# A change to a kernel

A Trainium2 kernel in raw Bass. Each change is traced through the code before it is run; then its result is given, and at the end why.

## The kernel

This version passes the check below. Parts that the changes do not touch are left out, as marked.

~~~python
from contextlib import ExitStack
import numpy as np
import concourse.bass as bass
from concourse import mybir
F32 = mybir.dt.float32
I32 = mybir.dt.int32
BF16 = mybir.dt.bfloat16
F16 = mybir.dt.float16
F32R = mybir.dt.float32r
ALU = mybir.AluOpType
ACT = mybir.ActivationFunctionType
AXX = mybir.AxisListType.X
P = 128
EVENTS = [
    "order_in", "order_psum", "order_known", "sort_counts_in", "sort_tri_in", "sort_tri_psum", "sort_starts",
    "pool_consts", "zeroed", "w_staged", "split_done", "parts1", "parts2", "parts3", "parts4", "dst_used", "same_in", "b2_o",
    "wrel_psum", "wrel_sb", "wvec_psum", "wvec_sb", "tri_in", "tri_psum", "end_ready", "root_t", "root_vt", "root_o",
    "root_used", "cnt_sqrt_in", "cnt_sqrt", "deg_in", "deg_sqrt", "c1_v", "c1_t", "c1_vt", "c1_h", "c1_relu", "c1_o",
    "c1_used", "lp_v", "lp_t", "lp_vt", "lp_o", "lp_used", "log_in", "log_sqrt", "log_rat", "log_ln", "lp_n2",
    "lp_tanh", "agg_n2", "agg_n",
] + [f"ln_in{i}" for i in range(4)] + [f"ln_out{i}" for i in range(4)] \
  + [f"tab{i}" for i in range(5)] + ["strad_in", "strad_out", "strad_used", "out_ready"]
def build_gnn(nc, x, src, dst, attr, type230, type90, weight, w0a, b0a, w0b, b0b, root0,
              w1a, b1a, w1b, b1b, relw, loopw, relemb, Ws, Wa, bases, comp, out):
    N, C = x.shape
    E = src.shape[0]
    HID = w0a.shape[1]
    CC = C * C
# ... lines 29 to 32 left out
    TILES = E // P
    CH = 25
    NCH = TILES // CH
    S = 5
    IT = NCH // S
    assert CH * NCH == TILES and S * IT == NCH
    NQ, NJ = 125, 100
    assert NQ * NJ == N
    PAIRS = [(2 * j, min(2, CH - 2 * j)) for j in range((CH + 1) // 2)]
    NPR = len(PAIRS)
    QUADS = [(4 * i, min(4, CH - 4 * i)) for i in range((CH + 3) // 4)]
    NQD = len(QUADS)
    RH = R2 // 2
    assert 2 * RH == R2 and RH <= P
    NF = NJ * C
    BLK = [(8 * C * b, min(8 * C, NF - 8 * C * b)) for b in range((NF + 8 * C - 1) // (8 * C))]
    CW = [17, 16, 16, 17, 32]
    GW = [32, 16, 16, 16, 17]
    GA = [32, 16, 16, 17, 17]
    CI = [16, 0, 0, 17, 16]
    PK = [0, 11, 11, 5, 5]
    NPK = max(PK)
    BK, JR = 4, NJ // 4
    JC = C * JR
    PW = [0, C, C, C, C + 1]
    PCOL = [(w * JR + 1) // 2 * 2 for w in PW]
    GRP = [(0, 3), (3, 3), (6, 3), (9, 2)]
    RGRP = [[], [], [], [(0, 3), (3, 2)], [(0, 3), (3, 2)]]
    NPG = [len(g) for g in RGRP]
    NGR = len(GRP)
    HALF = [(0, 12), (12, CH - 12)]
    NCOL = NPK
    PRIOR = [3, 3, 2, 2, 5]
    PICKED = [1, 2, 3, 4]
    RPK = PK[3]
    assert PK[4] == RPK and 3 * (C + 1) * JR <= 1600
    LOADS = [3, 2, 2, 1, 2]
    NAT = (CH + 7) // 8
    GROUPS = [[(slice(k, CH, 8), len(range(k, CH, 8))) for k in range(8)], None, None] + [
        [(slice(CH - PK[l] + t, CH - PK[l] + t + n), n) for t, n in RGRP[l]] + [(slice(t, t + n), n) for t, n in QUADS] for l in (3, 4)]
    BANKS = [[(2 * (k % 2), 2) for k in range(8)], None, None, [(0, 3), (4, 2)] + [(4 * (i % 2), 4) for i in range(6)] + [(3, 1)],
             [(0, 3), (3, 2), (5, 2), (0, 2), (2, 2), (4, 2), (6, 2), (3, 2), (7, 1)]]
    MATS = [0, 3, 4]
    SB = [25, 25, 25, 25, 15]
    SP_BLOCKS = [[(r, min(SB[l], NJ - r)) for r in range(0, NJ, SB[l])] for l in range(5)]
    CURV, MIN_NORM, BALL_EPS, EPS, LN_EPS = 0.01, 1e-10, 1e-5, 1e-6, 1e-5
    SC = float(np.sqrt(CURV))
    BIG = 1e38
    MAGIC = 1.5 * 2 ** 23
    def mat_base(l):
        return sum(NCH * len(GROUPS[k]) for k in MATS if k < l)
    MFREE = 16
    FLIPS = [1, 3, 4]
    def flip_rounds(l):
        cols = NCOL * NCH if l == 1 else TILES
        blocks = [(P * b, min(P, cols - P * b)) for b in range((cols + P - 1) // P)]
        return [blocks[r:r + 16] for r in range(0, len(blocks), 16)]
    def flip_base(l):
        return sum(len(flip_rounds(k)) for k in FLIPS if k < l)
    def ga_base(l):
        return 16 * IT * sum(CH - k for k in PK[:l])
    def hot_base(l):
        return NCH * (NGR * min(l - 1, 2) + max(l - 3, 0))
    def row_base(l):
        return 16 * IT * (min(l - 1, 2) + 2 * max(l - 3, 0))
    def ld_base(l):
        return 16 * IT * sum(LOADS[:l])
    with ExitStack() as ctx:
        def sb(name, shape, dt=F32):
            return ctx.enter_context(nc.sbuf_tensor(name, shape, dt))
        def sem(name):
            return ctx.enter_context(nc.semaphore(name))
        seg_dram = [nc.dram_tensor(f"running{l}", (E, CW[l]), F32, kind="Internal").ap() for l in range(5)]
        tab_dram = [nc.dram_tensor(f"table{l}", (N, GW[l]), F32, kind="Internal").ap() for l in range(5)]
        RECW = C + 5
        W_WGT, W_SRC, W_T2, W_T3, W_DST = range(C, C + 5)
        sorted_dram = nc.dram_tensor("sorted_edges", (E, RECW), F32, kind="Internal").ap()
        term_dram = nc.dram_tensor("edge_term", (E,), F32, kind="Internal").ap()
        code_dram = nc.dram_tensor("pick_codes", (NCH, NCOL * P), F16, kind="Internal").ap()
        type_dram = [nc.dram_tensor(f"edge_types{l}", (NCH, CH * P), BF16, kind="Internal").ap() for l in (3, 4)]
        cursor_dram = nc.dram_tensor("cursors", (N + P, 1), F32, kind="Internal").ap()
        wrel_dram = nc.dram_tensor("wrel", (C, R3, C), F32, kind="Internal").ap()
        PS = ctx.enter_context(nc.psum_tensor("PS", [P, 8, 512], F32))
        PSF = PS.rearrange("p b n -> p (b n)") if hasattr(PS, "rearrange") else PS[:].rearrange("p b n -> p (b n)")
# ... lines 117 to 135 left out
        same = sb("same", [P, TILES], BF16)
        late = sb("late", [P, max(2 * NF, TILES + 1)])
        dq = late[:, :].bitcast(BF16)[:, 0:TILES]
        dr = late[:, :].bitcast(BF16)[:, TILES + 1:2 * TILES + 1]
        LOOP = late[:, 0:NF]
        Z = late[:, NF:2 * NF]
# ... lines 142 to 144 left out
        hot = sb("hot", [P, 2 * CH * P], F32R)
        poneh = hot[:, 0:BK * NPK * P].rearrange("p (m n) -> p m n", m=BK)
        oneh = hot[:, :].rearrange("p (h n) -> p h n", h=2)
        tparts = sb("tparts", [P, 2, BK * PCOL[4]], F32R)
        negbank = sb("negbank", [P, BK])
        identh = sb("identh", [P, P], F16)
        unsorted = sb("unsorted", [1, 1], I32)
# ... lines 152 to 190 left out
        pdist = big1[:, 0:BK * NPK * P // 2].bitcast(BF16).rearrange("p (m n) -> p m n", m=BK)
        X = sb("X", [P, NF])
        BASE = sb("BASE", [P, NF])
        Y = sb("Y", [P, NF])
# ... lines 195 to 199 left out
        rsel = sb("rsel", [P, NCH * NPK], BF16)
# ... lines 201 to 204 left out
        chosen = big2[:, 0:6 * JC].rearrange("p (g t c r) -> p g t c r", g=2, t=3, r=JR)
# ... lines 206 to 219 left out
        gathered = [sem(f"gathered{s}") for s in range(S)]
# ... lines 221 to 237 left out
        poneh_ready = sem("poneh_ready")
        picks, picks_free = sem("picks"), sem("picks_free")
# ... lines 240 to 249 left out
        def e_view(a, k0):
            return a.rearrange("(p t) -> p t", p=P)[:, bass.ds(k0, CH)]
        def gatv(s, l):
            return (gat if l else gat0)[:, s, 0:CH * GA[l]].rearrange("p (t c) -> p t c", c=GA[l])
        def matv(l, j, n):
            K, b = CI[l], BANKS[l][j][0]
            if j < NPG[l]:
                return PS[:, b:b + n, 0:PW[l] * JR].rearrange("p t (c r) -> p t c r", r=JR)
            if l == 3:
                return PS[:, b:b + n, 0:C * K].rearrange("p t (o i) -> p t o i", i=K)
            return PSF[:, 512 * b:512 * b + n * CC].rearrange("p (t o i) -> p t o i", t=n, i=K)
        HOME = [0, 1, 0, 1, 2]
        def msgv(s, l):
            return msg[:, HOME[s], 0:CH * CW[l]].rearrange("p (t c) -> p t c", c=CW[l])
        def accv(s, l):
            return acc[:, HOME[s], 0:CW[l] * (CH + 1)].rearrange("p (c t) -> p t c", t=CH + 1)
        def maskv(s):
            return mask[:, HOME[s], :].rearrange("p (c t) -> p c t", t=CH + 1)
        def nodes(a, w=C):
            return a.rearrange("p (r c) -> p r c", c=w)
        def bc_c(a, w=C):
            return a.unsqueeze(2).to_broadcast([a.shape[0], a.shape[1], w])
        def bc_r(a, n):
            return a.unsqueeze(1).to_broadcast([a.shape[0], n, a.shape[1]])
# ... lines 274 to 278 left out
        def _(sp):
            def load_dst(of):
                for to, frm in ((big2[:, 0:TILES].bitcast(I32), of), (nxt[0:P - 1, :], of[1:P, 0:1]),
                                (nxt[P - 1:P, :], of[P - 1:P, TILES - 1:TILES])):
                    sp.dma_start(to, frm, allow_slow_non_contiguous=True).then_inc(dld, 16)
# ... lines 284 to 288 left out
            def w(to, of):
                sp.dma_start(to, of, allow_slow_non_contiguous=True).then_inc(wld, 16)
                n_w[0] += 1
# ... lines 292 to 314 left out
            with sp.If(resort):
# ... lines 316 to 320 left out
                for sweep in range(2):
                    sp.wait_ge(ev["sort_counts_in" if sweep == 0 else "sort_starts"], 1)
                    sp.dma_start(cursor_dram[0:N].rearrange("(q r) a -> q (r a)", q=NQ), cnt[0:NQ, :]).then_inc(cur_set, 16)
                    with sp.Fori(0, TILES) as t:
                        sp.wait_ge(tile_free, t + (TILES * sweep + 1))
                        sp.sem_inc(sp_steps, 1)
                        sp.dma_start(recd[:, :], dstt[:, bass.ds(t, 1)], allow_slow_non_contiguous=True).then_inc(dst_in[sweep], 16)
                        if sweep:
                            for i, (to, a) in enumerate(pieces):
# ... lines 330 to 338 left out
            def load(l, it, s):
# ... lines 340 to 353 left out
                with sp.Else():
                    for to, a, _ in edge_words:
                        sp.dma_start(to[:, s, :], e_view(a, k0)).then_inc(loaded[s], 16)
                    if l == 0:
                        sp.dma_start(att[:, s, :].rearrange("p (t c) -> p t c", c=C),
                                     attr.rearrange("(p t) c -> p t c", p=P)[:, bass.ds(k0, CH), :]).then_inc(loaded[s], 16)
                if l == 4:
                    sp.dma_start(term[:, s, :], e_view(term_dram, k0)).then_inc(loaded[s], 16)
            def store(l, it, s):
                k0 = it * (S * CH) + CH * s
                if l == 0:
                    sp.wait_ge(term_ready, it * S + (s + 2))
                    sp.dma_start(e_view(term_dram, k0), term[:, s, :]).then_inc(term_st[s], 16)
                sp.wait_ge(chunks_done, it * S + (NCH * l + s + 1 + S))
                sp.dma_start(seg_dram[l].rearrange("(p t) c -> p t c", p=P)[:, bass.ds(k0, CH), :],
                             msgv(s, l)).then_inc(stored[s], 16)
            LAG = 3
            def spread_rows(l, it, s):
                sp.wait_ge(rows_used, it * S + ((l - 1) * NCH + s + 1 + S - PRIOR[s]))
                if l >= 3:
                    c0 = (NPK - RPK) * P
                    sp.dma_start(rcodes[:, HOME[s], :],
                                 code_dram[bass.ds(it * S + s, 1), c0:c0 + RPK * P].rearrange("a n -> (a n)").partition_broadcast(P)
                                 ).then_inc(rows_in[s], 16)
                n = NCOL * P if l <= 2 else CH * P
                of = code_dram if l <= 2 else type_dram[l - 3]
                sp.dma_start((rows_h if l <= 2 else rows_b)[:, HOME[s], 0:n],
                             of[bass.ds(it * S + s, 1), :].rearrange("a n -> (a n)").partition_broadcast(P)
                             ).then_inc(rows_in[s], 16)
            def flip(l):
# ... lines 384 to 387 left out
                with sp.Else():
                    sp.dma_start(words, a.rearrange("(p t) -> p t", p=P)).then_inc(sld, 16)
                sp.wait_ge(flip_sb, flip_base(l) + len(flip_rounds(l)))
                to = (code_dram if l == 1 else type_dram[l - 3]).rearrange("k (t p) -> (k t) p", p=P)
                of = (flip_h if l == 1 else flip_b)
# ... lines 393 to 398 left out
            def table(i, of):
                sp.wait_ge(ev[f"tab{i}"], 1)
                sp.dma_start(tab_dram[i].rearrange("(q r) c -> q (r c)", q=NQ), of).then_inc(tab_st, 16)
            for l in range(5):
# ... lines 403 to 405 left out
                if l == 4:
                    for s in range(S):
                        sp.wait_ge(term_st[s], 16 * (IT + 1))
                for s in range(S):
                    load(l, 0, s)
# ... lines 411 to 436 left out
                if l:
                    spread_rows(l, IT - 1, S - 1)
                for s in range(S - LAG, S):
                    store(l, IT - 1, s)
            sp.wait_ge(ev["out_ready"], 1)
            sp.dma_start(out.rearrange("(q r) c -> q (r c)", q=NQ), X[0:NQ, :]).then_inc(out_st, 16)
            sp.wait_ge(out_st, 16)
            sp.wait_ge(tab_st, 16 * 5)
            for s in range(S):
                sp.wait_ge(stored[s], 16 * (5 * IT + 1))
        @block.gpsimd
        def _(pool):
# ... lines 449 to 451 left out
            pool.iota(negrel[:, :], [[-RH, 2]], base=0, channel_multiplier=-1, allow_small_or_imprecise_dtypes=True)
            pool.iota(negbank[:, :], [[-P, BK]], base=0, channel_multiplier=-1, allow_small_or_imprecise_dtypes=True)
            pool.drain()
            pool.affine_select(ident[:, :], ident[:, :], [[-1, P]], ALU.not_equal, 1.0, base=0, channel_multiplier=1)
# ... lines 456 to 467 left out
            with pool.If(resort):
                pool.sem_inc(tile_free, 1)
                for sweep in range(2):
                    with pool.Fori(0, TILES) as t:
# ... lines 472 to 474 left out
                        pool.indirect_dma_start(cur[:, :], None, cursor_dram[:, :],
                                                bass.IndirectOffsetOnAxis(ap=recd[:, :], axis=0)).then_inc(cur_in[sweep], 16)
                        pool.wait_ge(places, t + (TILES * sweep + 1))
                        pool.sem_inc(sort_tiles, 1)
                        pool.indirect_dma_start(cursor_dram[:, :], bass.IndirectOffsetOnAxis(ap=curi[:, :], axis=0),
                                                curn[:, :], None).then_inc(cur_out[sweep], 16)
                        if sweep:
                            for piece in rec_in:
                                pool.wait_ge(piece, t * 16 + 16)
                                pool.sem_inc(sort_tiles, 1)
                            pool.indirect_dma_start(sorted_dram[:, :], bass.IndirectOffsetOnAxis(ap=posi[:, :], axis=0),
                                                    rec[:, :], None).then_inc(rec_out, 16)
                            pool.wait_ge(rec_out, t * 16 + 16)
                        pool.wait_ge(cur_out[sweep], t * 16 + 16)
                        pool.sem_inc(tile_free, 1)
            with pool.Else():
                pool.sem_inc(sort_tiles, 1)
            for l in range(5):
                pool.wait_ge(tab_st, 16 * (l + 1))
                with pool.Fori(0, IT) as it:
                    for s in range(S):
                        pool.wait_ge(loaded[s], it * (16 * LOADS[l]) + (ld_base(l) + 16 * LOADS[l]))
                        pool.sem_inc(pool_chunks, 1)
                        g = gatv(s, l)
                        for j in range(CH - PK[l]):
                            pool.indirect_dma_start(g[:, j, 0:GW[l]], None, tab_dram[l][:, :],
                                                    bass.IndirectOffsetOnAxis(ap=idx[:, s, j:j + 1], axis=0)
                                                    ).then_inc(gathered[s], 16)
                for s in range(S):
                    pool.wait_ge(stored[s], 16 * (IT * (l + 1) + 1))
                pool.wait_ge(ev["end_ready"], 1)
                v = big1[:, 0:NJ * CW[l]].rearrange("p (r c) -> p r c", c=CW[l])
                for j in range(NJ):
                    pool.indirect_dma_start(v[:, j, :], None, seg_dram[l][:, :],
                                            bass.IndirectOffsetOnAxis(ap=endi[:, j:j + 1], axis=0)
                                            ).then_inc(node_rows, 16)
        @block.tensor
        def _(pe):
            def transposes(of, ready):
                for b, (c0, n) in enumerate(BLK):
                    last = pe.transpose(PS[0:n, 4 + b // 4, (b % 4) * P:(b % 4) * P + NQ],
                                        of[0:NQ, c0:c0 + n], ident[0:NQ, 0:NQ])
                last.then_inc(ready, 1)
            def node_product(kron, done, of=VT):
                for b, (c0, n) in enumerate(BLK):
                    last = pe.matmul(PSF[0:NQ, c0:c0 + n], of[0:n, b, :], kron[0:n, 0:n], start=True, stop=True)
                last.then_inc(done, 1)
            def straddle(l):
                pe.wait_ge(ev["strad_in"], l + 1)
                for b, (r0, n) in enumerate(SP_BLOCKS[l]):
                    last = pe.matmul(PS[0:NQ, b, 0:n * CW[l]], ohqL[:, :], big2[:, r0 * CW[l]:(r0 + n) * CW[l]],
                                     start=True, stop=True)
                last.then_inc(ev["strad_out"], 1)
# ... lines 528 to 561 left out
            def mats_wait(l, m, it, j):
                n, (b, w) = len(BANKS[l]), BANKS[l][j]
                ago = next(d for d in range(1, n + 1) if BANKS[l][j - d][0] < b + w and b < sum(BANKS[l][j - d]))
                pe.wait_ge(mats_free, it * (S * n) + (m + MFREE + j - ago + 1))
            NG0 = len(GROUPS[0])
            with pe.Fori(0, IT) as it:
                def turn_attributes(s):
                    pe.wait_ge(loaded[s], it * (16 * LOADS[0]) + 16 * LOADS[0])
                    for b in range(4):
                        n = min(8 * C, CH * C - 8 * C * b)
                        last = pe.transpose(PS[0:n, 6, b * P:b * P + P], att[:, s, 8 * C * b:8 * C * b + n], ident[:, :])
                    last.then_inc(at_psum, 1)
                for s in range(S):
# ... lines 575 to 578 left out
                    def hidden(k):
                        n = P * GROUPS[0][k][1]
                        pe.matmul(PS[:, 4 + k % 2, 0:n], w0blk[:, k, :], atT[:, 0:n], start=True, stop=True).then_inc(h_psum, 1)
# ... lines 582 to 585 left out
                    hidden(0)
                    for k, (tiles, n) in enumerate(GROUPS[0]):
                        if k + 1 < NG0:
                            hidden(k + 1)
# ... lines 590 to 608 left out
            pe.wait_ge(ev["tri_in"], 1)
            pe.matmul(PS[0:NQ, 6, 0:1], tri[0:NQ, 0:NQ], nsc[0:NQ, 0:1], start=True, stop=True).then_inc(ev["tri_psum"], 1)
            straddle(0)
            def flip(l):
                of, one = (flat_h, identh) if l == 1 else (flat_b, identb)
                pe.wait_ge(flat_ready, FLIPS.index(l) + 1)
                for r, blocks in enumerate(flip_rounds(l)):
                    if r:
                        pe.wait_ge(flip_sb, flip_base(l) + r)
                    for b, (c0, n) in enumerate(blocks):
                        last = pe.matmul(PS[0:n, 4 + b // 4, b % 4 * P:b % 4 * P + P], of[:, c0:c0 + n], one[:, :],
                                         start=True, stop=True)
                    last.then_inc(flip_psum, 1)
            def pick_pass(l):
                y = PICKED.index(l)
                pe.wait_ge(ev[f"parts{l}"], 1)
                with pe.Fori(0, IT) as it:
                    for s in range(S):
                        for i, (t0, n) in enumerate(GRP):
                            pe.wait_ge(poneh_ready, it * (S * NGR) + (NGR * (y * NCH + s) + i + 1))
                            back = i - 1 if i >= 2 else max(k for k in range(NGR) if k % 2 == i) + 1 - NGR
                            pe.wait_ge(picks_free, it * (S * NGR) + (NGR * (y * NCH + s) + NGR + back))
                            for u in range(n):
                                o = PS[:, 4 * (i % 2) + u, 0:JC]
                                c = slice((t0 + u) * P, (t0 + u) * P + P)
                                for m in range(BK):
                                    for k in range(2):
                                        last = pe.matmul(o, poneh[0:NQ, m, c], tparts[0:NQ, k, m * JC:m * JC + JC],
                                                         start=m == 0 and k == 0, stop=m == BK - 1 and k == 1)
                            last.then_inc(picks, 1)
            flip(1)
            pe.wait_ge(ev["strad_used"], 1)
            pick_pass(1)
            straddle(1)
            pe.wait_ge(ev["c1_v"], 1)
            transposes(Y, ev["c1_t"])
            pe.wait_ge(ev["c1_vt"], 1)
            pe.wait_ge(ev["strad_used"], 2)
            for q in range(NJ // 4):
                b, h = q // 2, q % 2
                n = BLK[b][1]
                last = pe.matmul(PS[:, q // 4, (q % 4) * P:(q % 4) * P + NQ],
                                 k_w1a[0:n, 4 * h:4 * h + 4, :].rearrange("p k o -> p (k o)"), VT[0:n, b, :],
# ... lines 652 to 669 left out
            def relation_pass(l):
                halves = 2 if l == 3 else 1
                K = RH if l == 3 else R3
# ... lines 673 to 675 left out
                parts = [(h, k) for h in range(halves) for k in range(2)]
                ng, pg, pc = len(GROUPS[l]), NPG[l], PCOL[l]
                pe.wait_ge(ev[f"parts{l}"], 1)
                with pe.Fori(0, IT) as it:
                    for s in range(S):
                        pe.wait_ge(poneh_ready, it * S + (hot_base(l) + s + 1))
                        for i, (t0, n) in enumerate(RGRP[l]):
                            mats_wait(l, c0 + ng * s, it, i)
                            for u in range(n):
                                o = PS[:, BANKS[l][i][0] + u, 0:pc]
                                c = slice((t0 + u) * P, (t0 + u) * P + P)
                                for m in range(BK):
                                    for k in range(2):
                                        last = pe.matmul(o, rhot[0:NQ, m, c], tparts[0:NQ, k, m * pc:m * pc + pc],
                                                         start=m == 0 and k == 0, stop=m == BK - 1 and k == 1)
                            last.then_inc(mats, 1)
                        for i, (t0, n) in enumerate(QUADS):
                            for b, (h0, _) in enumerate(HALF):
                                if t0 == h0:
                                    pe.wait_ge(oneh_ready, it * (S * 2) + (o0 + 2 * s + b + 1))
                            mats_wait(l, c0 + ng * s, it, pg + i)
                            for u in range(n):
                                b = BANKS[l][pg + i][0]
                                o = PS[:, b + u, 0:CC + C] if l == 3 else \
                                    PS[:, b + u // 2, (u % 2) * CC:(u % 2) * CC + CC]
                                for z, (h, k) in enumerate(parts):
                                    rhs = tab[0:K, k, h, :] if l == 3 else tab[0:K, k, :]
                                    last = pe.matmul(o, oneh[0:K, h, (t0 + u) * P:(t0 + u) * P + P], rhs,
                                                     start=z == 0, stop=z == len(parts) - 1)
                            last.then_inc(mats, 1)
            pe.wait_ge(ev["split_done"], 1)
# ... lines 707 to 713 left out
        def _(act):
            act.wait_ge(ev["w_staged"], 1)
            act.wait_ge(ev["zeroed"], 1)
            def run_mask(l, it, s):
                act.wait_ge(chunks_done, it * S + (NCH * l + s + S - 1))
                act.activation(maskv(s)[:, :, 1:CH + 1], bc_r(same[:, bass.ds(it * (S * CH) + CH * s, CH)], 17),
                               ACT.Identity).then_inc(masked, 1)
            act.wait_ge(ev["same_in"], 1)
            with act.Fori(0, IT) as it:
                for s in range(S):
                    act.wait_ge(at_psum, it * S + (s + 1))
                    act.copy(atT[:, 0:3 * P], PS[:, 6, 0:3 * P])
                    act.copy(atT[0:C, 3 * P:4 * P], PS[0:C, 6, 3 * P:4 * P]).then_inc(at_sb, 1)
                    run_mask(0, it, s)
                    for k, (_, n) in enumerate(GROUPS[0]):
                        act.wait_ge(h_psum, it * (S * len(GROUPS[0])) + (len(GROUPS[0]) * s + k + 1))
                        if k == 0:
                            act.wait_ge(term_st[s], it * 16 + 16)
                            act.copy(term[:, s, :], PS[:, 6, 0:CH]).then_inc(term_ready, 1)
                        act.activation(hsb[:, k % 2, 0:n * P], PS[:, 4 + k % 2, 0:n * P], ACT.Relu,
                                       bias=b0a_sb[:, 0:1]).then_inc(h_sb, 1)
            def root_of(wait, to, of, done):
                act.wait_ge(ev[wait], 1)
                act.activation(to, of, ACT.Sqrt).then_inc(ev[done], 1)
            def flip(l):
                to = flip_h if l == 1 else flip_b
                for r, blocks in enumerate(flip_rounds(l)):
                    act.wait_ge(flip_psum, flip_base(l) + r + 1)
                    for b in range(0, len(blocks), 4):
                        c0, n = blocks[b][0], sum(k == P for _, k in blocks[b:b + 4]) * P
                        if n:
                            last = act.copy(to[:, c0:c0 + n], PS[:, 4 + b // 4, 0:n])
                    b, (c0, n) = len(blocks) - 1, blocks[-1]
                    if n < P:
                        last = act.copy(to[0:n, c0:c0 + P], PS[0:n, 4 + b // 4, b % 4 * P:b % 4 * P + P])
                    last.then_inc(flip_sb, 1)
            root_of("cnt_sqrt_in", na[0:NQ, 1, :], na[0:NQ, 0, :], "cnt_sqrt")
            flip(1)
            root_of("deg_in", na[0:NQ, 1, :], na[0:NQ, 0, :], "deg_sqrt")
            root_of("ln_in0", na[0:NQ, 3, :], na[0:NQ, 2, :], "ln_out0")
            def pick_digits(l):
                y = PICKED.index(l)
                with act.Fori(0, IT) as it:
                    for s in range(S):
                        act.wait_ge(rows_in[s], it * 16 + (row_base(l) + 16))
                        code = rows_h[:, HOME[s], :]
                        for m in range(BK):
                            last = act.activation(pdist[:, m, :], code[:, 0:NPK * P], ACT.Abs, bias=negbank[:, m:m + 1])
                        last.then_inc(rows_used, 1)
                        act.drain()
                        for i, (t0, n) in enumerate(GRP):
                            act.wait_ge(picks, it * (S * NGR) + (NGR * (y * NCH + s) + i + 1))
                            c = slice(t0 * P, t0 * P + n * P)
                            act.activation(poneh[:, :, c], pdist[:, :, c], ACT.Relu, bias=ones_col[:, 0:1],
                                           scale=-1.0).then_inc(poneh_ready, 1)
                        run_mask(l, it, s)
                        act.drain()
            pick_digits(1)
            act.wait_ge(ev["c1_h"], 1)
            h1T = big2[:, 0:NJ // 4 * NQ].rearrange("p (q n) -> p q n", n=NQ)
            for b in range(7):
                n = min(4, NJ // 4 - 4 * b)
                last = act.activation(h1T[:, 4 * b:4 * b + n, :],
                                      PS[:, b, 0:n * P].rearrange("p (q n) -> p q n", n=P)[:, :, 0:NQ],
                                      ACT.Relu, bias=b1a_sb[:, 0:1])
            last.then_inc(ev["c1_relu"], 1)
            pick_digits(2)
            flip(3)
            root_of("ln_in1", na[0:NQ, 3, :], na[0:NQ, 2, :], "ln_out1")
            root_of("log_in", na[0:NQ, 1, :], na[0:NQ, 0, :], "log_sqrt")
            act.wait_ge(ev["log_rat"], 1)
# ... lines 785 to 789 left out
            def norms(n):
                act.wait_ge(norm2, n)
                act.activation(sml[:, 2, :], sml[:, 1, :], ACT.Sqrt)
                act.drain()
                act.activation(sml[:, 3, :], sml[:, 2, :], ACT.Tanh, scale=SC).then_inc(tanhs, 1)
            def running_out(l, it, s):
                act.wait_ge(scanned, it * S + (NCH * (l - 3) + s + 1))
                act.wait_ge(stored[(2, 3, 0, 1, 4)[s]], it * 16 + 16 * (IT * l + 1 + (s in (2, 3))))
                act.copy(msgv(s, l), accv(s, l)[:, 1:CH + 1, :]).then_inc(chunks_done, 1)
            def one_hots(l, it, s, peeled):
                o0, ng = mat_base(l), len(GROUPS[l])
                halves = 2 if l == 3 else 1
                act.wait_ge(rows_in[s], it * 32 + (row_base(l) + 32))
                for m in range(BK):
                    act.activation(rdist[:, m, :], rcodes[:, HOME[s], :], ACT.Abs, bias=negbank[:, m:m + 1])
                for h in range(halves):
                    last = act.activation(dist[:, h, :], rows_b[:, HOME[s], :], ACT.Abs, bias=negrel[:, h:h + 1])
                last.then_inc(rows_used, 1)
                act.drain()
                act.wait_ge(mats, it * (S * ng) + (o0 + ng * s - ng + NPG[l]))
                act.activation(rhot[:, :, :], rdist[:, :, :], ACT.Relu, bias=ones_col[:, 0:1], scale=-1.0).then_inc(poneh_ready, 1)
                for b, (t0, n) in enumerate(HALF):
                    if b == 1 and l == 3:
                        if s >= 2:
                            running_out(3, it, s - 2)
                        elif not peeled:
                            running_out(3, it - 1, s + S - 2)
                        if s or not peeled:
                            norms(it * S + s)
                    act.wait_ge(mats, it * (S * ng) + (o0 + ng * s - ng + (NPG[l] + 3, ng)[b]))
                    c = slice(t0 * P, t0 * P + n * P)
                    act.activation(oneh[:, 0:halves, c], dist[:, 0:halves, c], ACT.Relu,
                                   bias=ones_col[:, 0:1], scale=-1.0).then_inc(oneh_ready, 1)
                if l == 4 and s:
                    running_out(4, it, s - 1)
                elif l == 4 and not peeled:
                    running_out(4, it - 1, S - 1)
                run_mask(l, it, s)
# ... lines 828 to 847 left out
        def _(dve):
            Q = slice(0, NQ)
            def then(ins):
                dve.drain()
                return ins
# ... lines 853 to 871 left out
            D = big1[:, 0:TILES]
            T = big2[:, 0:TILES]
            def take_dst():
                then(dve.tensor_copy(D, T.bitcast(I32)))
                then(dve.tensor_copy(nsc[:, 2:3], nxt[:, :]))
# ... lines 877 to 951 left out
            def split(to, n, p0=0, p1=P):
                r = spl_r[p0:p1, 0:n]
                then(dve.tensor_copy(to[0], r))
                then(dve.tensor_tensor(to[1], r, to[0].bitcast(F32), ALU.subtract))
            def turned_pairs(a):
                return a.rearrange("p (i o) -> p o i", i=C)
            def pairs(a):
                return a.rearrange("p (o i) -> p o i", i=C)
            then(dve.tensor_copy(spl_r[:, 0:CC], w0b_sb[:, :]))
            then(dve.tensor_copy(pairs(w0b_sb[:, :]), turned_pairs(spl_r[:, 0:CC])))
# ... lines 962 to 973 left out
            def turned(t, vt, to=VT):
                dve.wait_ge(ev[t], 1)
                dve.tensor_copy(to[:, 0:12, :].rearrange("p (b q) n -> p b q n", q=4),
                                PS[:, 4:7, :].rearrange("p b (q n) -> p b q n", q=4)[:, :, :, 0:NQ])
                n = BLK[12][1]
                dve.tensor_copy(to[0:n, 12, :], PS[0:n, 7, 0:NQ]).then_inc(ev[vt], 1)
# ... lines 980 to 990 left out
            def sums_free(l, it, s):
                dve.wait_ge(chunks_done, it * S + (S + NCH * l + s + 1 - PRIOR[s]))
            def message_free(l, it, s):
                dve.wait_ge(stored[(2, 3, 0, 1, 4)[s]], it * 16 + 16 * (IT * l + 1 + (s in (2, 3))))
            def scans(l, it, s):
                W = CW[l]
                dve.wait_ge(masked, it * S + (NCH * l + s + 1))
                for c0 in range(0, W, 17 if W == 17 else C):
                    n = min(17 if W == 17 else C, W - c0) * (CH + 1)
                    a = acc[:, HOME[s], c0 * (CH + 1):c0 * (CH + 1) + n]
                    last = dve.tensor_tensor_scan(a, mask[:, HOME[s], 0:n], a, 0.0, ALU.mult, ALU.add)
                if l >= 3:
                    last.then_inc(scanned, 1)
                dve.drain()
                dve.tensor_copy(accv((s + 1) % S, l)[:, 0, :], accv(s, l)[:, CH, :])
                if l >= 3:
                    return
                message_free(l, it, s)
                dve.tensor_copy(msgv(s, l), accv(s, l)[:, 1:CH + 1, :]).then_inc(chunks_done, 1)
                dve.drain()
            def chunk_in(l, it, s):
                dve.drain()
                dve.wait_ge(loaded[s], it * (16 * LOADS[l]) + (ld_base(l) + 16 * LOADS[l]))
            def columns_in(l, it, s):
                dve.wait_ge(gathered[s], it * (16 * (CH - PK[l])) + (ga_base(l) + 16 * (CH - PK[l])))
            def nodes_of_bank(l, it, s, iota):
                n = PK[l]
                r = rsel[:, bass.ds(it * (S * NPK) + (NPK * s + NPK - n), n)]
                then(dve.tensor_tensor(sel[:, 0:n], bc_r(iota, n), bc_c(r, JR), ALU.is_equal))
                dve.drain()
            def matrices(l, it, s, col, amid=None):
                c0, groups = mat_base(l), GROUPS[l]
                g, m = gatv(s, l), msgv(s, l) if l == 3 else accv(s, l)[:, 1:CH + 1, :]
                K = CI[l]
                pg = NPG[l]
                def products(j):
                    n = groups[j][1]
                    if j < pg:
                        return rprod[:, j % 2, 0:n * PW[l] * JR].rearrange("p (t c r) -> p t c r", t=n, r=JR)
                    if pg:
                        return rprod[:, j % 2, 0:n * C * K].rearrange("p (t o i) -> p t o i", t=n, i=K)
                    return prod[:, j % 2, 0:n * C * K].rearrange("p (t o i) -> p t o i", t=n, i=K)
                def reduce(j):
                    to = g[:, groups[j][0], 0:PW[l]] if j < pg else m[:, groups[j][0], col:col + C]
                    dve.tensor_reduce(to, products(j), AXX, ALU.add)
                for j, (tiles, n) in enumerate(groups):
                    if j == pg:
                        if pg:
                            reduce(j - 1)
                        columns_in(l, it, s)
                    if l == 3 and j == pg + 1:
                        message_free(l, it, s)
                    dve.wait_ge(mats, it * (S * len(groups)) + (c0 + len(groups) * s + j + 1))
                    if j < pg:
                        t0 = RGRP[l][j][0]
                        xs = sel[:, t0:t0 + n].unsqueeze(2).to_broadcast([P, n, PW[l], JR])
                    else:
                        xs = g[:, tiles, 0:K].unsqueeze(2).to_broadcast([P, n, C, K])
                    dve.tensor_tensor(products(j), matv(l, j, n), xs, ALU.mult).then_inc(mats_free, 1)
                    if j and j != pg:
                        reduce(j - 1)
                    if amid is not None and j >= pg:
                        amid(j - pg)
                    dve.drain()
                then(reduce(len(groups) - 1))
            def pick_codes():
                nk = NCH * NPK
                f = Y[:, 0:nk].rearrange("p (k t) -> p k t", t=NPK)
                g = late[:, 0:nk].rearrange("p (k t) -> p k t", t=NPK)
                h = late[:, nk:2 * nk].rearrange("p (k t) -> p k t", t=NPK)
                codes = flat_h[:, 0:nk].rearrange("p (k t) -> p k t", t=NPK)
                def whole(to, of, d):
                    then(dve.tensor_scalar(to, of, 1.0 / d, 0.5 / d - 0.5, ALU.mult, ALU.add))
                    then(dve.tensor_scalar(to, to, MAGIC, None, ALU.add))
                    then(dve.tensor_scalar(to, to, -MAGIC, None, ALU.add))
                dve.wait_ge(sld, 16)
                then(dve.tensor_copy(f, words.rearrange("p (k t) -> p k t", t=CH)[:, :, CH - NPK:CH]))
                whole(g, f, NJ)
                then(dve.scalar_tensor_tensor(f, g, -float(NJ), f, ALU.mult, ALU.add))
                whole(h, f, JR)
                then(dve.scalar_tensor_tensor(codes, h, float(P), g, ALU.mult, ALU.add))
                dve.scalar_tensor_tensor(rsel[:, :].rearrange("p (k t) -> p k t", t=NPK), h, -float(JR), f, ALU.mult, ALU.add)
                dve.drain()
                dve.sem_inc(flat_ready, 1)
                dve.wait_ge(flip_st, 32)
            def flat_types(l):
                dve.wait_ge(sld, 16 * FLIPS.index(l) + 16)
                then(dve.tensor_copy(flat_b, words))
                dve.drain()
                dve.sem_inc(flat_ready, 1)
                dve.wait_ge(flip_psum, flip_base(l) + len(flip_rounds(l)))
            with dve.Fori(0, IT) as it:
                for s in range(S):
# ... lines 1084 to 1086 left out
                    def one_hots(j):
                        k = bass.ds(it * (S * CH) + CH * s, CH)
                        if j == 3:
                            dve.wait_ge(hist_done, it * S + (s + 1))
                            dve.tensor_tensor(ohq[:, :, :], bc_r(iota_ps[:, 0:NQ], CH), bc_c(dq[:, k], NQ), ALU.is_equal)
                            dve.tensor_tensor(ohr[:, :, :], bc_r(iota_ps[:, 0:NJ], CH), bc_c(dr[:, k], NJ),
                                              ALU.is_equal).then_inc(ohr_built, 1)
# ... lines 1094 to 1107 left out
            dve.drain()
            then(dve.tensor_scalar(na[Q, 0, :], cnt[Q, :], 1.0, None, ALU.max))
            dve.sem_inc(ev["cnt_sqrt_in"], 1)
            dve.wait_ge(ev["cnt_sqrt"], 1)
            then(dve.reciprocal(isq[Q, :], na[Q, 1, :]))
            def segment(l):
                tail = msgv(S - 1, l)[:, CH - 1, :]
                W = CW[l]
# ... lines 1116 to 1128 left out
                dve.wait_ge(ev["strad_out"], l + 1)
                for b, (r0, n) in enumerate(SP_BLOCKS[l]):
                    o = big1[Q, r0 * W:(r0 + n) * W]
                    dve.tensor_tensor(o, o, PS[0:NQ, b, 0:n * W], ALU.add)
                dve.drain()
                dve.sem_inc(ev["strad_used"], 1)
                return v
            def layer_norm(i, y):
                yv = nodes(y)
                zv = nodes(Z[Q, :])
                then(dve.tensor_reduce(na[Q, 0, :], yv, AXX, ALU.add))
                then(dve.tensor_scalar(na[Q, 1, :], na[Q, 0, :], 1.0 / C, None, ALU.mult))
                then(dve.tensor_tensor(yv, yv, bc_c(na[Q, 1, :]), ALU.subtract))
                then(dve.tensor_tensor(zv, yv, yv, ALU.mult))
                then(dve.tensor_reduce(na[Q, 0, :], zv, AXX, ALU.add))
                then(dve.tensor_scalar(na[Q, 2, :], na[Q, 0, :], 1.0 / C, LN_EPS, ALU.mult, ALU.add))
                dve.sem_inc(ev[f"ln_in{i}"], 1)
# ... lines 1146 to 1150 left out
            dve.tensor_scalar(na[Q, 6, :], na[Q, 5, :], 0.0, None, ALU.is_gt)
            then(dve.tensor_scalar(na[Q, 0, :], na[Q, 5, :], 1e-37, None, ALU.max))
            dve.sem_inc(ev["deg_in"], 1)
            dve.wait_ge(ev["deg_sqrt"], 1)
            then(dve.reciprocal(na[Q, 4, :], na[Q, 1, :]))
            dve.tensor_tensor(dis[Q, :], na[Q, 4, :], na[Q, 6, :], ALU.mult)
            then(dve.tensor_tensor(nodes(Y[Q, :]), nodes(BASE[Q, :]), v[:, :, 0:C], ALU.add))
            layer_norm(0, Y[Q, :])
            def table_parts(l):
                w, n = PW[l], PCOL[l]
                k = w * JR
                r = big2[Q, 0:BK * n]
                for m in range(BK):
                    dve.tensor_copy(r[:, m * n:m * n + k].rearrange("p (c r) -> p c r", c=w),
                                    tabo[Q, m * k:m * k + k].rearrange("p (r c) -> p c r", c=w))
                dve.drain()
                then(dve.tensor_copy(tparts[Q, 0, 0:BK * n], r))
                then(dve.tensor_tensor(tparts[Q, 1, 0:BK * n], r, tparts[Q, 0, 0:BK * n].bitcast(F32), ALU.subtract))
                dve.sem_inc(ev[f"parts{l}"], 1)
            def gcn_pass(l):
                n = PK[l]
                y = PICKED.index(l)
                then(dve.tensor_copy(iota_jr, iota_f[:, 0:JR]))
                def pick_sum(s, i):
                    t0, w = GRP[i]
                    return dve.tensor_reduce(gatv(s, l)[:, CH - n + t0:CH - n + t0 + w, :], chosen[:, i % 2, 0:w], AXX, ALU.add)
                with dve.Fori(0, IT) as it:
                    for s in range(S):
                        chunk_in(l, it, s)
                        nodes_of_bank(l, it, s, iota_jr)
                        for i, (t0, w) in enumerate(GRP):
                            dve.wait_ge(picks, it * (S * NGR) + (NGR * (y * NCH + s) + NGR + i + 1))
                            b = 4 * (i % 2)
                            dve.tensor_tensor(chosen[:, i % 2, 0:w], PS[:, b:b + w, 0:JC].rearrange("p t (c r) -> p t c r", r=JR),
                                              sel[:, t0:t0 + w].unsqueeze(2).to_broadcast([P, w, C, JR]), ALU.mult
                                              ).then_inc(picks_free, 1)
                            if i:
                                pick_sum(s, i - 1)
                            dve.drain()
                        pick_sum(s, NGR - 1)
                        dve.drain()
                        columns_in(l, it, s)
                        then(dve.tensor_tensor(accv(s, l)[:, 1:CH + 1, :], gatv(s, l),
                                               wgt[:, s, :].unsqueeze(2).to_broadcast([P, CH, C]), ALU.mult))
                        scans(l, it, s)
            then(dve.tensor_tensor(nodes(tabo[Q, 0:NF]), nodes(X[Q, :]), bc_c(dis[Q, :]), ALU.mult))
            dve.sem_inc(ev["tab1"], 1)
            table_parts(1)
            gcn_pass(1)
# ... lines 1200 to 1217 left out
            def norm2_of(xv):
                then(dve.tensor_tensor(nodes(Y[Q, :]), xv, xv, ALU.mult))
                then(dve.tensor_reduce(na[Q, 7, :], nodes(Y[Q, :]), AXX, ALU.add))
                then(dve.tensor_scalar(na[Q, 0, :], na[Q, 7, :], MIN_NORM, None, ALU.max))
            norm2_of(nodes(X[Q, :]))
            dve.sem_inc(ev["log_in"], 1)
# ... lines 1224 to 1287 left out
            def hyper_chunk(it, s, amid):
                mv = msgv(s, 3)[:, :, 0:C]
                sq = prod[:, 0, 0:CH * C].rearrange("p (t c) -> p t c", c=C)
                chunk_in(3, it, s)
                nodes_of_bank(3, it, s, iota_f[:, 0:JR])
                matrices(3, it, s, 0, amid)
                then(dve.tensor_tensor(sq, mv, mv, ALU.mult))
                then(dve.tensor_reduce(sml[:, 0, :], sq, AXX, ALU.add))
                dve.tensor_scalar(sml[:, 1, :], sml[:, 0, :], MIN_NORM, None, ALU.max).then_inc(norm2, 1)
            for s in range(S):
                hyper_chunk(0, s, (lambda j, s=s: finish(0, s - 1, j)) if s else None)
# ... lines 1299 to 1313 left out
            G = BASE
# ... lines 1315 to 1355 left out
                    def whole_term(i):
                        if i == 1:
                            dve.tensor_tensor(sml[:, 1, :], term[:, s, :], gatv(s, 4)[:, :, C], ALU.add)
# ... lines 1359 to 1367 left out
_INS = ["x", "src", "dst", "edge_attr_16", "edge_type_230", "edge_type_90", "edge_weight",
# ... lines 1369 to 1372 left out
def kernel(**inputs):
# ... lines 1374 to 1379 left out
    for name in _INS:
        a = _np.ascontiguousarray(inputs[name])
        arrays[f"in_{name}"] = a
        args.append(nc.dram_tensor(f"in_{name}", a.shape, _mybir.dt.from_np(a.dtype), kind="ExternalInput").ap())
    o = nc.dram_tensor("out_x", inputs["x"].shape, _mybir.dt.float32, kind="ExternalOutput").ap()
# ... lines 1385 to 1388 left out
~~~

## The check

Each version is built for the chip and then run in the instruction-level simulator with its race detector on. The run must end, and the outputs must be finite and agree with the reference within bounds. A version can fail by a data race, a semaphore race, a deadlock, NaN or inf, wrong values, a read of memory that it has not written, or a refusal by the build. The simulator fills memory that was never written with NaN and refuses most reads of bytes that still belong to an earlier tile.

## Change 1, to the kernel above

~~~diff
--- before.py
+++ after.py
@@ -51,15 +51,18 @@
     GA = [32, 16, 16, 17, 17]
     CI = [16, 0, 0, 17, 16]
     PK = [0, 11, 11, 5, 5]
-    NPK = max(PK)
+    MORE = [0, 1, 0, 1, 0]
+    NPK = max(PK) + max(MORE)
+    def picked(l, s):
+        return PK[l] + (MORE[s] if l in (1, 2) else 0)
     BK, JR = 4, NJ // 4
     JC = C * JR
     PW = [0, C, C, C, C + 1]
     PCOL = [(w * JR + 1) // 2 * 2 for w in PW]
-    GRP = [(0, 3), (3, 3), (6, 3), (9, 2)]
+    GRPS = [[(0, 3), (3, 3), (6, 3), (9, 2 + more)] for more in MORE]
     RGRP = [[], [], [], [(0, 3), (3, 2)], [(0, 3), (3, 2)]]
     NPG = [len(g) for g in RGRP]
-    NGR = len(GRP)
+    NGR = len(GRPS[0])
     HALF = [(0, 12), (12, CH - 12)]
     NCOL = NPK
     PRIOR = [3, 3, 2, 2, 5]
@@ -90,7 +93,7 @@
     def flip_base(l):
         return sum(len(flip_rounds(k)) for k in FLIPS if k < l)
     def ga_base(l):
-        return 16 * IT * sum(CH - k for k in PK[:l])
+        return [16 * IT * sum(CH - picked(k, s) for k in range(l)) for s in range(S)]
     def hot_base(l):
         return NCH * (NGR * min(l - 1, 2) + max(l - 3, 0))
     def row_base(l):
@@ -496,7 +499,8 @@
                         pool.wait_ge(loaded[s], it * (16 * LOADS[l]) + (ld_base(l) + 16 * LOADS[l]))
                         pool.sem_inc(pool_chunks, 1)
                         g = gatv(s, l)
-                        for j in range(CH - PK[l]):
+                        first = CH - NPK if l in (1, 2) else CH - PK[l]
+                        for j in [j for j in range(CH) if not first <= j < first + picked(l, s)]:
                             pool.indirect_dma_start(g[:, j, 0:GW[l]], None, tab_dram[l][:, :],
                                                     bass.IndirectOffsetOnAxis(ap=idx[:, s, j:j + 1], axis=0)
                                                     ).then_inc(gathered[s], 16)
@@ -624,7 +628,7 @@
                 pe.wait_ge(ev[f"parts{l}"], 1)
                 with pe.Fori(0, IT) as it:
                     for s in range(S):
-                        for i, (t0, n) in enumerate(GRP):
+                        for i, (t0, n) in enumerate(GRPS[s]):
                             pe.wait_ge(poneh_ready, it * (S * NGR) + (NGR * (y * NCH + s) + i + 1))
                             back = i - 1 if i >= 2 else max(k for k in range(NGR) if k % 2 == i) + 1 - NGR
                             pe.wait_ge(picks_free, it * (S * NGR) + (NGR * (y * NCH + s) + NGR + back))
@@ -757,11 +761,12 @@
                     for s in range(S):
                         act.wait_ge(rows_in[s], it * 16 + (row_base(l) + 16))
                         code = rows_h[:, HOME[s], :]
+                        w = picked(l, s) * P
                         for m in range(BK):
-                            last = act.activation(pdist[:, m, :], code[:, 0:NPK * P], ACT.Abs, bias=negbank[:, m:m + 1])
+                            last = act.activation(pdist[:, m, 0:w], code[:, 0:w], ACT.Abs, bias=negbank[:, m:m + 1])
                         last.then_inc(rows_used, 1)
                         act.drain()
-                        for i, (t0, n) in enumerate(GRP):
+                        for i, (t0, n) in enumerate(GRPS[s]):
                             act.wait_ge(picks, it * (S * NGR) + (NGR * (y * NCH + s) + i + 1))
                             c = slice(t0 * P, t0 * P + n * P)
                             act.activation(poneh[:, :, c], pdist[:, :, c], ACT.Relu, bias=ones_col[:, 0:1],
@@ -1012,10 +1017,11 @@
                 dve.drain()
                 dve.wait_ge(loaded[s], it * (16 * LOADS[l]) + (ld_base(l) + 16 * LOADS[l]))
             def columns_in(l, it, s):
-                dve.wait_ge(gathered[s], it * (16 * (CH - PK[l])) + (ga_base(l) + 16 * (CH - PK[l])))
+                n = 16 * (CH - picked(l, s))
+                dve.wait_ge(gathered[s], it * n + (ga_base(l)[s] + n))
             def nodes_of_bank(l, it, s, iota):
-                n = PK[l]
-                r = rsel[:, bass.ds(it * (S * NPK) + (NPK * s + NPK - n), n)]
+                n = picked(l, s)
+                r = rsel[:, bass.ds(it * (S * NPK) + (NPK * s + (0 if l in (1, 2) else NPK - n)), n)]
                 then(dve.tensor_tensor(sel[:, 0:n], bc_r(iota, n), bc_c(r, JR), ALU.is_equal))
                 dve.drain()
             def matrices(l, it, s, col, amid=None):
@@ -1168,17 +1174,17 @@
                 then(dve.tensor_tensor(tparts[Q, 1, 0:BK * n], r, tparts[Q, 0, 0:BK * n].bitcast(F32), ALU.subtract))
                 dve.sem_inc(ev[f"parts{l}"], 1)
             def gcn_pass(l):
-                n = PK[l]
                 y = PICKED.index(l)
                 then(dve.tensor_copy(iota_jr, iota_f[:, 0:JR]))
                 def pick_sum(s, i):
-                    t0, w = GRP[i]
-                    return dve.tensor_reduce(gatv(s, l)[:, CH - n + t0:CH - n + t0 + w, :], chosen[:, i % 2, 0:w], AXX, ALU.add)
+                    t0, w = GRPS[s][i]
+                    t0 += CH - NPK
+                    return dve.tensor_reduce(gatv(s, l)[:, t0:t0 + w, :], chosen[:, i % 2, 0:w], AXX, ALU.add)
                 with dve.Fori(0, IT) as it:
                     for s in range(S):
                         chunk_in(l, it, s)
                         nodes_of_bank(l, it, s, iota_jr)
-                        for i, (t0, w) in enumerate(GRP):
+                        for i, (t0, w) in enumerate(GRPS[s]):
                             dve.wait_ge(picks, it * (S * NGR) + (NGR * (y * NCH + s) + NGR + i + 1))
                             b = 4 * (i % 2)
                             dve.tensor_tensor(chosen[:, i % 2, 0:w], PS[:, b:b + w, 0:JC].rearrange("p t (c r) -> p t c r", r=JR),
~~~

### Trace

1. The hunks in order.
 - Constants: `MORE = [0, 1, 0, 1, 0]`, `NPK` 11 to 12, new `picked(l, s)`, and `GRPS` per slot. `NPK` feeds `NCOL`, `code_dram`, `poneh`, `pdist`, `rsel`, `flip_rounds(1)` and `c0` in `spread_rows`.
 - `ga_base` returns one base per slot, for the `gathered[s]` semaphores.
 - Pool gather loop: which columns `j` of `gat` are gathered, and how many increments follow.
 - PE `pick_pass`: groups per slot, PSUM banks 0-2 and 4-6, columns of `poneh`.
 - ACT `pick_digits`: width `w` of `pdist` and groups per slot.
 - DVE `columns_in` and `nodes_of_bank`: waits on `gathered[s]`, slice of `rsel`, width of `sel`.
 - DVE `gcn_pass`: `GRPS[s]`, and `pick_sum` targets starting at `CH - NPK`.

2. Constants by hand. `max(PK) + max(MORE)` = 12. `picked(1,s)` and `picked(2,s)` are 11, 12, 11, 12, 11; `picked(0,s)` = 0; `picked(3,s)` and `picked(4,s)` = 5. `GRPS[0]` ends in (9, 2), covering 0..10; `GRPS[1]` ends in (9, 3), covering 0..11. Every list has four groups, so `NGR = len(GRPS[0])` = 4 as before, and every base built from `NGR` (`hot_base`, the `picks` and `picks_free` waits) keeps its value.

3. Printed views. `poneh` takes 4·12·128 = 6144 of the 2·25·128 = 6400 columns of `hot`: fits. `pdist` takes 3072 words of `big1`; `v = big1[:, 0:NJ * CW[l]]` with `CW[4]` = 32 already reaches 3200, so it fits. `chosen` has `t=3`, enough for w = 3, and its size 6·400 = 2400 words is unchanged. The shapes of `sel`, `rows_h`, `rcodes`, `flat_h`, `flip_h` and `iota_jr` are not printed. One more column costs about 2·NCH bytes in `rsel` and 256 bytes per home slot if `rows_h` is sized by `NCOL`; the SBUF total cannot be formed.

4. Does `pick_codes` overrun `Y` or `late`? It needs nk = 12·NCH, with `Y` 1600 wide and `late` at least 3200 wide. E is not printed. NCH is a multiple of 5. `nk <= 1600` holds for NCH up to 133, and `2 * nk <= 3200` gives the same bound. The passing code with 11 allows up to 145. For layer 4, `term` only sees CH. A bound on TILES comes from `D = big1[:, 0:TILES]`, and `late` is declared `max(2 * NF, TILES + 1)`, which suggests a TILES close to 3200. With NCH = 125, TILES = 3125 and nk = 1500, which fits; NCH = 130 gives 1560 and fits; 135 would not. The question stays open only for that narrow range.

5. Flip of the codes. With NCH = 125, cols = 1500: eleven full blocks and one of 92, twelve blocks in one round (limit 16), so `flip_base` is unchanged. PE puts block 11 at bank 6, columns 384..511. ACT copies b = 0, 4 with n = 512, then b = 8 with n = 384, then the partial block `to[0:n, c0:c0 + P]` up to column 1536. All three banks and the last offset match the PE's writes. `dve.wait_ge(flip_st, 32)` needs two stores; a full part and a partial part remain, as with 1375 = 10·128 + 95. The store lines of the SP's `flip` are left out, so that count is not settled further.

6. Does the code layout match the tiles? `f` takes tiles `CH - NPK:CH` = 13..24. `codes` and `rsel` therefore hold index t for tile 13 + t. Row k of `code_dram` is (t p), 12·128 wide. For slot 0, `code[:, 0:1408]` holds t = 0..10, tiles 13..23. For slot 1, 1536 columns hold tiles 13..24. `nodes_of_bank` takes `NPK * s + 0` with n = 11 or 12, also tiles from 13. `pick_sum` adds 25 − 12 = 13: slot 0 group 3 writes 22..23, slot 1 writes 22..24. All three agree.

7. Layers 3 and 4: `c0 = (NPK - RPK) * P` = 7·128, so `rcodes` holds t = 7..11, tiles 20..24. `nodes_of_bank` offset `NPK - n` = 7. `GROUPS` uses `CH - PK[l]` = 20. Agreement. The maximum code is 3·128 + 124 = 508, an exact integer in fp16.

8. Pool gathers. For l = 1, first = 13. Slot 0 skips 13..23 and gathers 0..12 and 24: 14 DMAs. Slot 1 skips 13..24: 13 DMAs. For l = 0, first = 25 and `picked` is 0, so all 25. For l = 3, first = 20 and 0..19 are gathered. Every tile is written exactly once per chunk, by gather or by `pick_sum`, before `columns_in` and the product over the whole `gatv`. The index column `idx[:, s, 24:25]` was loaded for all CH tiles, under the same wait on `loaded[s]`.

9. Do the `gathered` waits count right? Slot 0, l = 1, it = 0: base 16·IT·25, wait base + 224; Pool adds 14·16 = 224. Slot 1: base the same, wait + 208 = 13·16. Middle trip it = 3, slot 1: base + 3·208 + 208 = four chunks. l = 2 slot 1: base 16·IT·(25 + 13). l = 3 slot 0: 16·IT·(25 + 14 + 14), then + 320 for 20 gathers. Each wait is for the full total of its slot, which is what the Trainium skill asks in its DMA page: only the full multiple of 16 per DMA says that the data landed. Each semaphore belongs to one slot.

10. Can a gather of tile 24 meet an older access of it? In slot 0, layer 1, trip it + 1, the gather waits `loaded[s]` as tile 0's does; the guard inside `load` is left out, but the older readers of tile 24 and of tile 0 are the same full `gatv` product, so the guard covers both. Crossing layers, Pool waits `tab_st` and the segment's `stored`. `pick_sum` now writes tile 13, formerly gathered: the earlier gather of that slot was awaited by DVE's own `columns_in`, and the present gathers skip 13. Concurrent DMA and DVE writes are to disjoint columns.

11. PE and PSUM. Group 3 of slot 1 now writes bank 6 as well; group 1 already uses 4..6. The wait for i = 3: back = 2, value NGR·chunk + 6. DVE has freed group 1 of this chunk once `picks_free` passes its initial 4 by 4·chunk + 2, which is exactly that. So bank 6 is free. For i = 1, back = 3 + 1 − 4 = 0: chunk·4 + 4, group 3 of the previous chunk freed, including its third bank. Each bank starts with `start=m == 0 and k == 0` and runs a complete chain, so the clearing of bits touches no other group.

12. ACT and `poneh`. Columns 1408..1535 are written in slot 1 by group 3 after `picks` for group 3 of slot 0; the reader of the previous content (slot 3 of the trip before) precedes it in the PE's program order. Matmuls complete in order by the TensorE page of the Trainium skill. Slot 0 reads `pdist[:, :, 1152:1408]`, within w = 1408, so no unwritten word is read; slot 1 writes 1536 before reading 1536. `act.drain()` stands between the writes and the reads, and the one at the chunk's end covers the overwrite. `poneh` up to 6144 against `oneh` in layer 3: ACT first passes `flip(3)`, whose `flip_psum` comes after PE's `pick_pass(2)` if the unprinted order holds.

13. DVE. `chosen[:, 1, 0:3]` for group 3 is fully written before `pick_sum(s, NGR - 1)`, with `dve.drain()` between. `sel[:, 0:12]` is written before `sel[:, 9:12]` is read. Iota and `rsel` broadcasts have equal shapes [P, n, JR]. `pick_sum` in slot 0 uses `GRPS[0]` for both offset and width. The loop variable `w` of `gcn_pass` is not used by `pick_sum`, which unpacks its own.

14. Leftover names: `GRP` and the scalar use of `ga_base` have no printed survivor. `picked` is defined before use, and `ga_base` reads `S`, defined earlier.

15. Weighing. No fault follows from the printed lines. The remaining risks are sizes in unprinted declarations (`sel`, `rows_h`, `flip_h`, the SBUF total) and NCH above 133. The riskiest new access is the gather of tile 24 beside `pick_sum` on 13..23; `for j in [j for j in range(CH) if not first <= j < first + picked(l, s)]` together with `n = 16 * (CH - picked(l, s))` closes it. The forecast is a pass.

Verdict before the run: it passes the check (chance of passing: 83 in 100).

### Result

The version passed the check. It also gave the right result on a Trainium2 chip.

## Why change 1 passed

A near version failed with a data race:

~~~text
RaceCondition: Single-core race (core 0)
WRITE(hot) without proper synchronization with prior op READ(hot) which is PE instruction #8427, but this WRITE is only synchronized with PE instructions through #8425.
Prior Instruction I-5902 :  PE Matmult out=[dt.float32@PS_set+2048:[[4096, 128], [1, 400]]] in=[dt.float32r@tparts_set+1704:[[3408, 125], [1, 400]], dt.float32r@hot_set+384:[[6400, 125], [1, 128]]] start_tensor_calc=False stop_tensor_calc=False tile_size=(128, 128) tile_position=(0, 0) 
[cut]
~~~

From that version to this one (the hunks that bear on the fault; 3 others are left out):

~~~diff
--- before.py
+++ after.py
@@ -628,5 +629,4 @@
                 with pe.Fori(0, IT) as it:
                     for s in range(S):
-                        a0 = NPK - picked(l, s)
                         for i, (t0, n) in enumerate(GRPS[s]):
                             pe.wait_ge(poneh_ready, it * (S * NGR) + (NGR * (y * NCH + s) + i + 1))
@@ -635,5 +635,5 @@
                             for u in range(n):
                                 o = PS[:, 4 * (i % 2) + u, 0:JC]
-                                c = slice((a0 + t0 + u) * P, (a0 + t0 + u) * P + P)
+                                c = slice((t0 + u) * P, (t0 + u) * P + P)
                                 for m in range(BK):
                                     for k in range(2):
@@ -762,12 +762,12 @@
                         act.wait_ge(rows_in[s], it * 16 + (row_base(l) + 16))
                         code = rows_h[:, HOME[s], :]
-                        a0 = (NPK - picked(l, s)) * P
+                        w = picked(l, s) * P
                         for m in range(BK):
-                            last = act.activation(pdist[:, m, a0:NPK * P], code[:, a0:NPK * P], ACT.Abs, bias=negbank[:, m:m + 1])
+                            last = act.activation(pdist[:, m, 0:w], code[:, 0:w], ACT.Abs, bias=negbank[:, m:m + 1])
                         last.then_inc(rows_used, 1)
                         act.drain()
                         for i, (t0, n) in enumerate(GRPS[s]):
                             act.wait_ge(picks, it * (S * NGR) + (NGR * (y * NCH + s) + i + 1))
-                            c = slice(a0 + t0 * P, a0 + t0 * P + n * P)
+                            c = slice(t0 * P, t0 * P + n * P)
                             act.activation(poneh[:, :, c], pdist[:, :, c], ACT.Relu, bias=ones_col[:, 0:1],
                                            scale=-1.0).then_inc(poneh_ready, 1)
~~~

The fragile place is the reuse of `poneh` between ACT and PE. Before overwriting group i's columns, ACT waits `picks` for 4·chunk + i + 1. Against DVE's wait for the same group, which has `NGR` more, that means only group i of the previous chunk is finished. The wait suffices only if PE's later groups of that chunk do not read those columns.

Here `c = slice(t0 * P, t0 * P + n * P)` on ACT and `c = slice((t0 + u) * P, (t0 + u) * P + P)` on PE start at 0, 3, 6 and 9 in every slot. Only group 3 widens, to columns 9..11, and no later group follows it.

The near version added `a0 = NPK - picked(l, s)`: 1 in slots 0, 2 and 4, and 0 in slots 1 and 3. Group 0 of slot 2 or 4 then writes columns 1..3, while group 1 of the slot before reads 3..5. The message fits: `hot_set+384` is column 3, `PS_set+2048` is bank 4, so group 1, first tile; `tparts_set+1704` is k = 1, m = 0. Cover through #8425 likely ends at group 0's last matmul. The writer, likely ACT's group 0 activation of the next slot, is not printed. The deciding rule comes from the code's semaphore counts and the message.

The trace in hindsight. The forecast was right. Step 12 comes nearest: it orders the new column 11 behind slot 3 of the trip before, which holds for slot 1, and checks `pdist` widths. It never tests columns 0..10 against the one-group wait on `picks`, nor says that equal group starts keep that wait sufficient. Step 15 names the gather of tile 24 as the riskiest access, while the near run shows the risk in `poneh`. Steps 5, 10 and 12 leaned on unprinted parts of the SP's `flip`, `load` and PE's order; step 4's TILES estimate was a guess. The pass settles, for this input, the doubts about NCH, `sel`, `rows_h`, `flip_h`, SBUF space and the `flip_st` count.

To carry over. When group sizes come to differ between slots that share a buffer, and a wait covers only the same-numbered group of the previous slot, check that no group's columns shift into what a later group of that slot still reads.
